# A change to a kernel

A Trainium2 kernel in raw Bass. Each change is traced through the code before it is run; then its result is given, and at the end why.

## The inputs

From the reference program:

~~~python
kernel_name = 'mk_decoder_postln_d2_seqx_r8_3a3897'
~~~

The reference program's inputs, by name, type and shape:

~~~text
x: float32 [32, 128, 128]
ctx_1024: float32 [32, 77, 128]
mask_Bx1x1xS2_if1: int32 [32, 1, 1, 77]
L0_attn_w_q: float32 [16, 64, 128]
L0_attn_w_k: float32 [16, 64, 128]
L0_attn_w_v: float32 [16, 64, 128]
L0_attn_w_o: float32 [128, 1024]
L0_xattn_Wq: float32 [128, 128]
L0_xattn_bq: float32 [128]
L0_xattn_Wk: float32 [128, 128]
L0_xattn_bk: float32 [128]
L0_xattn_Wv: float32 [128, 128]
L0_xattn_bv: float32 [128]
L0_xattn_Wo: float32 [128, 128]
L0_xattn_bo: float32 [128]
L0_xattn_w1: float32 [64, 3]
L0_xattn_b1: float32 [64]
L0_xattn_w2: float32 [64, 64]
L0_xattn_b2: float32 [64]
L0_xattn_w3: float32 [1, 64]
L0_xattn_b3: float32 [1]
L0_ffn_router_w: float32 [8, 128]
L0_ffn_expert_weights: float32 [8, 128, 128]
L1_attn_in_proj_w: float32 [512, 128]
L1_attn_conv_w: float32 [256, 1, 4]
L1_attn_conv_b: float32 [256]
L1_attn_x_proj_w: float32 [96, 256]
L1_attn_dt_proj_w: float32 [256, 64]
L1_attn_dt_proj_b: float32 [256]
L1_attn_A_log: float32 [256, 16]
L1_attn_D: float32 [256]
L1_attn_out_proj_w: float32 [128, 256]
L1_xattn_Wv: float32 [8, 8]
L1_xattn_Wk: float32 [8, 8]
L1_xattn_Wq: float32 [8, 8]
L1_xattn_Wo: float32 [128, 128]
L1_xattn_bo: float32 [128]
L1_ffn_gate_w: float32 [8, 128]
L1_ffn_w1: float32 [8, 128, 128]
L1_ffn_b1: float32 [8, 128]
L1_ffn_w2: float32 [8, 128, 128]
L1_ffn_b2: float32 [8, 128]
L1_ffn_w3: float32 [8, 128, 128]
L1_ffn_b3: float32 [8, 128]
L1_ffn_sw1: float32 [256, 128]
L1_ffn_sw2: float32 [256, 128]
L1_ffn_sw3: float32 [128, 256]
~~~

## The kernel

This version passes the check below. Parts that the changes do not touch are left out, as marked.

~~~python
from contextlib import ExitStack
import concourse.bass as bass
from concourse import mybir
F32 = mybir.dt.float32
BF16 = mybir.dt.bfloat16
I32 = mybir.dt.int32
ALU = mybir.AluOpType
ACT = mybir.ActivationFunctionType
X = mybir.AxisListType.X
P = 128
B = 32
G = 4
NG = B // G
W = G * P
SC = 77
# ... lines 16 to 18 left out
E = 8
DI, NS, DR, KC = 256, 16, 64, 4
# ... lines 21 to 28 left out
def tail_dve_variance(c, dve, n):
    dve.wait_ge(c.xs_loaded, (n + 1) * 16)
    dve.tensor_tensor(c.resid[:, :, :], c.y_bank[:, :].rearrange("p (j d) -> p j d", j=G), c.xs[:, :, :],
                      ALU.add).then_inc(c.resid_done, 1)
# ... lines 33 to 39 left out
    dve.tensor_scalar(c.var_eps[:, :], c.meanvar[:, :, 1], EPS, None, ALU.add).then_inc(c.var_done, 1)
def tail_dve_norm(c, dve, n):
# ... lines 42 to 45 left out
    for j in range(G):
        last = dve.tensor_scalar(c.ys[:, j, :], c.resid[:, j, :], c.meanvar[:, j, 0:1], c.rstd[:, j:j + 1],
                                 ALU.subtract, ALU.mult)
# ... lines 49 to 60 left out
        last = pe.transpose(bank[:, j * P:(j + 1) * P], c.ys[:, j, :], c.w["ident"][:, :])
    last.then_inc(c.y_transposed, 1)
def tail_act(c, act, n, bank):
# ... lines 64 to 67 left out
    act.activation(c.yTs[:, :], bank[:, :], ACT.Copy).then_inc(c.yT_copied, 1)
# ... lines 69 to 76 left out
def store_x(c, sp, n, g, target, target_T):
    sp.wait_ge(c.y_normed, n + 1)
    sp.dma_start(target[:, bass.ds(g * G, G), :], c.ys[:, :, :]).then_inc(c.y_stored, 16)
    if target_T is not None:
# ... lines 81 to 115 left out
def causal_attention(c, nc, stage):
# ... lines 117 to 141 left out
    with nc.Block() as block:
# ... lines 143 to 151 left out
        def _(pe):
# ... lines 153 to 205 left out
            def project_out(g, half):
                j = half // 2
                pe.wait_ge(outT_copied, g * (G * 2) + (half + 3))
                if half == 0:
                    pe.wait_ge(c.resid_done, g + n0 + 1)
                for m in range(4):
                    hp = 4 * (half % 2) + m
                    last = pe.matmul(c.y_bank[:, j * P:(j + 1) * P], heads_outT[:, half % 2, m, :],
                                     c.w["a_wo"][:, hp, :], start=(hp == 0), stop=(hp == 7))
                last.then_inc(outT_used, 1)
            with pe.Fori(0, NG) as g:
                project(g, 0, range(CH))
                for s in range(G * NQ + 5):
# ... lines 219 to 226 left out
                    if s >= 6 and s % 2 == 0:
                        project_out(g, (s - 6) // 2)
                tail_pe(c, pe, g + n0, outT_bank[0])
        @block.scalar
        def _(act):
            def copy_projection(g, j, chunks):
                for ch in chunks:
# ... lines 234 to 240 left out
                    src = proj_bank[ch % 2]
                    if ch < 4:
                        dst = (qT, kT)[ch // 2][:, r, 4 * (ch % 2):4 * (ch % 2) + 4, :]
                        act.activation(dst, src[:, :].rearrange("p (m t) -> p m t", m=4), ACT.Copy)\
                            .then_inc(proj_copied, 1)
                    else:
                        dst = v[:, r, 8 * (ch - 4):8 * (ch - 3), :]
                        act.activation(dst, src[:, :].rearrange("p (h d) -> p h d", h=8), ACT.Copy)\
                            .then_inc(proj_copied, 1)
            def exp(g, q):
                act.wait_ge(scores_shifted, g * (G * NQ) + (q + 1 + 2))
                act.activation(probs[:, q % 4, :, :], probs[:, q % 4, :, :], ACT.Exp, scale=float(AD) ** -0.5)\
                    .then_inc(probs_done, 1)
            def copy_probsT(g, q):
                act.wait_ge(transposed, g * (G * NQ) + (q + 1 + 4))
                act.wait_ge(pv_done, g * (G * NQ) + (q - 1 + 8))
                act.activation(probsT[:, q % 2, :, :], probsT_bank[:, :].rearrange("p (m t) -> p m t", m=4),
                               ACT.Copy).then_inc(probsT_copied, 1)
            def copy_outT(g, half):
                act.wait_ge(pv_done, g * (G * NQ) + (2 * half + 2 + 8))
                act.wait_ge(outT_used, g * (G * 2) + (half + 1))
                act.activation(heads_outT[:, half % 2, :, :], outT_bank[half % 2][:, :].rearrange("p (m t) -> p m t", m=4),
                               ACT.Copy).then_inc(outT_copied, 1)
# ... lines 264 to 277 left out
        def _(dve):
            def shift(g, q):
# ... lines 280 to 282 left out
                src = score_bank[q % 2][:, :].rearrange("p (m t) -> p m t", m=4)
                dve.tensor_reduce(row_max[:, q % 2, :], src, X, ALU.max)
                dve.drain()
                dve.tensor_tensor(probs[:, q % 4, :, :], src,
                                  row_max[:, q % 2, :].unsqueeze(2).broadcast_to([P, 4, P]),
                                  ALU.subtract).then_inc(scores_shifted, 1)
            def normalise(g, q):
                dve.wait_ge(probs_done, g * (G * NQ) + (q + 1))
                dve.tensor_reduce(row_sum[:, q % 2, :], probs[:, q % 4, :, :], X, ALU.add)
# ... lines 292 to 294 left out
                dve.tensor_tensor(probs[:, q % 4, :, :], probs[:, q % 4, :, :],
                                  row_inv[:, q % 2, :].unsqueeze(2).broadcast_to([P, 4, P]),
                                  ALU.mult).then_inc(normed, 1)
# ... lines 298 to 307 left out
def cross_attention(c, nc, stage):
# ... lines 309 to 311 left out
    NC = 4
    HC = XH // NC
# ... lines 314 to 338 left out
    ring_done, ring_free = sem(pre + "ring_done"), sem(pre + "ring_free")
# ... lines 340 to 345 left out
    if tempered:
        SCALE = XD ** -0.5
# ... lines 348 to 361 left out
    else:
        SCALE = float(P) ** -0.5
# ... lines 364 to 389 left out
    with nc.Block() as block:
# ... lines 391 to 396 left out
        def _(pool):
            def spread_keys(g, j):
                if j == 0:
                    pool.wait_ge(ring_free, k_free[0])
                pool.wait_ge(scores_done, g * G + (j + 1))
                pool.tensor_tensor(keys[:, j, :, :], k_sb[:, j, :].unsqueeze(1).broadcast_to([P, HC, SC]),
                                   own_head, ALU.mult).then_inc(keys_done, 1)
            def spread_values(g, j):
                block = v_spread[0:SC, j, :, :]
                own = bass.AP(block.tensor, block.offset, [block.ap[0], [HC * QF, NC], [QF + XD, HC], [1, XD]])
                src = v_sb[0:SC, j * P:(j + 1) * P].rearrange("p (q m d) -> p q m d", q=NC, m=HC)
                pool.wait_ge(pv_done, (g * G + (j + 1)) * NC)
                pool.tensor_tensor(own, src, v_bias[0:SC, :].rearrange("p (q m d) -> p q m d", q=NC, m=HC),
                                   ALU.add).then_inc(v_spread_done, 1)
            def scale(b, j):
# ... lines 412 to 414 left out
                pool.tensor_tensor(probs[:, j, :, :], raw[:, j, :, :],
                                   inv_t[:, j, :].unsqueeze(2).broadcast_to([P, XH, SC]),
                                   ALU.mult).then_inc(scaled, 1)
            def normalise(b, j):
                pool.wait_ge(sum_inverted, b * G + (j + 1))
                inverse = row_inv[:, j, :].unsqueeze(2).broadcast_to([P, XH, SC])
                pool.tensor_tensor(probs[:, j, :, :], probs[:, j, :, :], inverse, ALU.mult).then_inc(normed, 1)
            k_free = [None]
            def ahead(g, b, tail, base):
                if g is not None:
# ... lines 425 to 427 left out
                if tail is not None:
                    tail_pool(c, pool, tail + n0)
                if b is not None:
                    if tempered:
                        scale(b, 0)
                        scale(b, 1)
                    normalise(b, 0)
            def middle(g, b, base):
                if b is not None:
                    for j in range(1, G):
                        if tempered and j + 1 < G:
                            scale(b, j + 1)
                        normalise(b, j)
                if g is not None:
                    pool.wait_ge(ring_free, base + 2)
# ... lines 443 to 453 left out
        def _(pe):
            def entry(number):
                pe.wait_ge(ring_free, number + 1)
            def scores(g, j, base_q):
                if j == 0:
                    if tempered:
                        pe.wait_ge(ring_free, base_q + 3)
# ... lines 461 to 464 left out
                for q in range(NC):
                    out = score_banks[:, q, :, :]
                    if not tempered:
                        bias = key_bias[:, bass.ds(g * G + j, 1), :].broadcast_to([P, HC, SC])
                        pe.matmul(out, c.ident16[:, :], bias, start=True, stop=False)
# ... lines 470 to 492 left out
            def ahead(g, b, tail, base):
                if g is not None:
                    project(g, base)
                    scores(g, 0, base)
                if tail is not None:
                    tail_pe(c, pe, tail + n0, c.y_bank)
            def temperature_layer(g, k, base, order):
# ... lines 500 to 506 left out
                else:
                    pe.wait_ge(ring_free, base + order.index(f"mlp{k - 1}") + 3)
                    rows, weight, source = ((64, w["w1"], feats), (P, w["w2"], hidden1), (P, w["w3"], hidden2))[k - 1]
                    last = pe.matmul(out[0:rows, 0:G * XH], weight[:, :], source[:, :], start=True, stop=True)
# ... lines 511 to 521 left out
            def times_v(b, u, base, order):
# ... lines 523 to 526 left out
                pe.wait_ge(ring_free, base + (order.index(f"chunk{u}") + 3))
# ... lines 528 to 531 left out
            def project_out(b, j):
                pe.wait_ge(outT_copied, b * G + (j + 2))
                if j == 0:
                    pe.wait_ge(c.resid_done, b + n0 + 1)
                    if not c.last:
                        pe.wait_ge(c.yT_copied, b + n0 + 1)
                y = c.y_bank[:, j * P:(j + 1) * P]
                pe.matmul(y, heads_outT[:, j % 2, :], w["wo"][:, :], start=True, stop=False)
                pe.matmul(y, c.w["ones_row"][:, :], w["bo"][:, :], start=False, stop=True).then_inc(out_done, 1)
            def middle(g, b, base):
                order = middle_entries(g is not None, b is not None)
                for t in range(T + 3):
                    if g is not None and t in SCORES_AT:
# ... lines 545 to 547 left out
                    if b is not None:
# ... lines 549 to 552 left out
                        if t >= 6 and (t - 6) % NC == 0:
                            project_out(b, (t - 6) // NC)
# ... lines 555 to 561 left out
        def _(act):
            def first_exp(g, j):
                act.wait_ge(shift_done, g * G + (j + 2))
                act.wait_ge(sums_done, g * G + (j + 1))
                for power in (1, 2):
                    act.activation(exp1[:, j % 2, power - 1, :, :], raw[:, j, :, :], ACT.Exp,
                                   scale=power * SCALE).then_inc(exp1_done, 1)
            def exp(b, j):
                if tempered:
                    act.wait_ge(scaled, b * G + (j + 5))
                    act.activation(probs[:, j, :, :], probs[:, j, :, :], ACT.Exp, scale=0.5).then_inc(probs_done, 1)
                else:
                    act.wait_ge(shift_done, b * G + (j + 2))
                    act.wait_ge(pv_done, (b * G + (j + 1)) * NC)
                    act.activation(probs[:, j, :, :], raw[:, j, :, :], ACT.Exp, scale=SCALE).then_inc(probs_done, 1)
            def copy_queries(g, source, base):
                act.wait_ge(scores_done, g * G + 4)
                bias = w["bq"] if tempered else None
                for q in range(NC):
                    rows = slice(q * QF, (q + 1) * QF)
                    last = act.activation(q_quad[rows, q, :], source[rows, :], ACT.Identity,
                                          bias=bias[rows, 0:1] if tempered else 0.0)
                return last
            def ahead(g, b, tail, base):
                if g is not None:
# ... lines 587 to 589 left out
                    for i, name in enumerate(A_ENTRIES):
                        src = ring_bank[i % 2]
                        act.wait_ge(ring_done, base + (i + 1))
                        if name == "q":
                            act.activation(qT[:, :], src[:, :], ACT.Identity, bias=w["bq"][:, 0:1])
                            last = copy_queries(g, src, base)
                        elif name == "v":
                            act.wait_ge(v_spread_done, g * G + 1)
                            last = act.activation(v_sb[0:SC, :], src[0:SC, :], ACT.Copy)
                        else:
# ... lines 600 to 602 left out
                            last = act.activation(
                                k_sb[:, part:part + js, :], src[:, 0:js * SC].rearrange("p (j t) -> p j t", j=js),
                                ACT.Identity, bias=w["bk"][:, 0:1] if tempered else 0.0)
                        last.then_inc(ring_free, 1)
                if b is not None:
                    exp(b, 0)
                    exp(b, 1)
                if g is not None and tempered:
                    first_exp(g, 0)
                if tail is not None:
                    tail_act(c, act, tail + n0, c.y_bank)
            def temperature_layer(g, k, base, order):
                number = order.index(f"mlp{k}")
                src = ring_bank[number % 2]
                act.wait_ge(ring_done, base + (number + 1))
                out, rows, func, bias = ((feats, 3, ACT.Identity, w["feat_bias"]), (hidden1, 64, ACT.Gelu, w["b1"]),
                                         (hidden2, 64, ACT.Gelu, w["b2"]), (log_t, P, ACT.Identity, w["b3"]))[k]
                act.activation(out[:, :], src[0:rows, 0:G * XH], func, bias=bias[:, 0:1]).then_inc(ring_free, 1)
                if k == 3:
                    act.wait_ge(clipped, g + 1)
                    act.wait_ge(scaled, g * G + 4)
                    act.activation(inv_t[:, :, :].rearrange("p j h -> p (j h)"), clip_t[:, :], ACT.Exp, scale=-1.0)\
                        .then_inc(inv_t_ready, 1)
            def copy_chunk(b, u, base, order):
# ... lines 627 to 629 left out
                act.activation(probsT[0:SC, u % 2, :, :],
                               ring_bank[number % 2][0:SC, :].rearrange("p (m t) -> p m t", m=HC), ACT.Copy)\
                    .then_inc(ring_free, 1)
            def copy_outT(b, j):
                act.wait_ge(pv_done, (b * G + j) * NC + (NC + T))
                act.wait_ge(out_done, b * G + (j + 1))
                act.activation(heads_outT[:, j % 2, :], pv_bank[:, 0:P], ACT.Copy).then_inc(outT_copied, 1)
            def middle(g, b, base):
                order = middle_entries(g is not None, b is not None)
                for t in range(T + 3):
                    if f"mlp{t - MLP_AT}" in order:
                        temperature_layer(g, t - MLP_AT, base, order)
                    if b is not None:
# ... lines 643 to 648 left out
                    if g is not None and tempered and t - 2 in SCORES_AT:
                        first_exp(g, SCORES_AT.index(t - 2))
            ones_credit(act, [(ring_free, 2), (outT_copied, 1), (probs_done, 4)])
            act.wait_ge(zeros_set, 1)
            if not tempered:
                act.wait_ge(w_qk_done, 1)
                act.activation(w_qk[:, :], pv_bank[:, 0:P], ACT.Copy).then_inc(w_qk_copied, 1)
            run(act.Fori, ahead, middle)
        @block.vector
        def _(dve):
# ... lines 659 to 666 left out
            def sums(g, j):
                dve.wait_ge(exp1_done, (g * G + j) * 2 + 2)
                dve.tensor_reduce(sum1[:, j, :], exp1[:, j % 2, 0, :, :], X, ALU.add)
                dve.tensor_reduce(sum2[:, j, :], exp1[:, j % 2, 1, :, :], X, ALU.add).then_inc(sums_done, 1)
            def statistics(g):
                dve.tensor_reduce(qsum[:, :], qT[:, :].rearrange("p (j t) -> p j t", j=G), X, ALU.add)
                dve.tensor_reduce(ksum[:, :], k_sb[:, :, :], X, ALU.add)
                dve.drain()
                dve.reciprocal(inv1[:, :, :], sum1[:, :, :])
                dve.tensor_tensor(qk_sum[:, :], ksum[:, :], qsum[:, :], ALU.mult)
                dve.drain()
                dve.tensor_tensor(sum2[:, :, :], sum2[:, :, :], inv1[:, :, :], ALU.mult)
                dve.tensor_tensor(qk_heads[:, :, :], qk_sum[:, :].unsqueeze(2).broadcast_to([P, G, XH]),
                                  c.w["head_of"][:, :].unsqueeze(1).broadcast_to([P, G, XH]), ALU.mult)
                dve.drain()
                dve.tensor_tensor(sum2[:, :, :], sum2[:, :, :], inv1[:, :, :], ALU.mult).then_inc(feats_ready, 1)
            def clip(g, log_t_free):
                dve.wait_ge(ring_free, log_t_free)
                dve.tensor_scalar(clip_t[:, :], log_t[:, :], LOG_T_MIN, LOG_T_MAX, ALU.max, ALU.min)\
                    .then_inc(clipped, 1)
            def invert_sum(b, j):
                dve.wait_ge(probs_done, b * G + (j + 5))
                dve.tensor_reduce(row_sum[:, j, :], probs[:, j, :, :], X, ALU.add)
                dve.drain()
                dve.reciprocal(row_inv[:, j, :], row_sum[:, j, :]).then_inc(sum_inverted, 1)
            def ahead(g, b, tail, base):
                if tail is not None:
                    dve.wait_ge(out_done, tail * G + (G + 2))
                    tail_dve_variance(c, dve, tail + n0)
                if g is not None:
                    shift(g, 0)
                if tail is not None:
                    tail_dve_norm(c, dve, tail + n0)
                if b is not None:
                    invert_sum(b, 0)
                    invert_sum(b, 1)
            def middle(g, b, base):
                order = middle_entries(g is not None, b is not None)
                for j in range(G):
                    if g is not None and j + 1 < G:
                        shift(g, j + 1)
                    if b is not None and j + 2 < G:
                        invert_sum(b, j + 2)
                    if g is not None and tempered:
                        sums(g, j)
                if g is not None and tempered:
# ... lines 713 to 717 left out
            else:
                dve.wait_ge(mask_loaded, 16)
                dve.tensor_scalar(key_bias[:, :, :].rearrange("p b t -> p (b t)"), mask_int[:, :], 0, -1e20,
                                  ALU.is_equal, ALU.mult).then_inc(mask_ready, 1)
            run(dve.Fori, ahead, middle)
    memory.close()
class Router:
    def __init__(self, c, sb, sem, pre, weight):
        self.c, self.weight = c, weight
# ... lines 727 to 733 left out
    def pe(self, pe, g, bank):
        for j in range(G):
            last = pe.matmul(bank[:, j * E:(j + 1) * E], self.c.xTs[:, j * P:(j + 1) * P], self.weight[:, :],
# ... lines 737 to 741 left out
    def dve(self, dve, g, bank):
# ... lines 743 to 750 left out
        dve.tensor_reduce(self.total[:, :], self.probs[:, :, :], X, ALU.add)
# ... lines 752 to 754 left out
        dve.tensor_tensor(self.probs[:, :, :], self.probs[:, :, :],
                          self.inverse[:, :].unsqueeze(2).broadcast_to(wide), ALU.mult)
# ... lines 757 to 762 left out
        dve.tensor_tensor(self.equal[:, :, :, :], self.equal[:, :, :, :],
                          self.c.w["earlier"][:, :, :].unsqueeze(1).broadcast_to([P, G, E, E]), ALU.mult)
        dve.drain()
        dve.tensor_tensor(self.above[:, :, :, :], self.above[:, :, :, :], self.equal[:, :, :, :], ALU.add)
        dve.drain()
        dve.tensor_reduce(self.rank[:, :, :], self.above[:, :, :, :], X, ALU.add)
# ... lines 769 to 773 left out
        last = pe.matmul(out[:, j * P:(j + 1) * P], router.w[:, j, e:e + 1].broadcast_to([P, P]),
                         c.w["ident"][:, :], start=True, stop=True)
    return last
def linear_experts(c, nc, stage):
# ... lines 778 to 785 left out
    probs_w, bias = sb("e_probs_w", [P, G, E]), sb("e_bias", [P, G])
    w_done, scaled_done, used = sem("e_w_done"), sem("e_scaled_done"), sem("e_used")
    w_bank = [bank(1), bank(2)]
    with nc.Block() as block:
# ... lines 790 to 825 left out
        def _(dve):
            ones_credit(dve, [(scaled_done, 2), (used, R)])
            with dve.Fori(0, NG) as g:
                wide = [P, G, E]
                router.dve(dve, g, bank(0))
                dve.tensor_tensor(router.w[:, :, :], router.probs[:, :, :], router.chosen[:, :, :], ALU.mult)
                dve.drain()
                dve.tensor_reduce(top_sum[:, :], router.w[:, :, :], X, ALU.add)
                dve.drain()
                dve.tensor_scalar(top_sum[:, :], top_sum[:, :], 1e-6, None, ALU.add)
# ... lines 836 to 838 left out
                dve.tensor_tensor(router.w[:, :, :], router.w[:, :, :],
                                  router.inverse[:, :].unsqueeze(2).broadcast_to(wide), ALU.mult)\
                    .then_inc(router.routed, 1)
                dve.drain()
                dve.tensor_tensor(probs_w[:, :, :], router.probs[:, :, :], router.w[:, :, :], ALU.mult)
                for e in range(E):
# ... lines 845 to 848 left out
                    dve.tensor_tensor(scaled[:, e % R, :], w_bank[e % 2][:, :], c.xTs[:, :], ALU.mult)\
                        .then_inc(scaled_done, 1)
                dve.tensor_reduce(bias[:, :], probs_w[:, :, :], X, ALU.add)
                dve.drain()
                dve.wait_ge(c.xs_loaded, (g + n0 + 1) * 16)
                for j in range(G):
                    dve.tensor_scalar(c.xs[:, j, :], c.xs[:, j, :], bias[:, j:j + 1], None, ALU.add)
# ... lines 856 to 859 left out
def gated_experts(c, nc, stage):
# ... lines 861 to 864 left out
    NSH = 2
# ... lines 866 to 877 left out
    with nc.Block() as block:
# ... lines 879 to 886 left out
        def _(pe):
            def weight(g, s):
# ... lines 889 to 924 left out
            with pe.Fori(0, NG) as g:
# ... lines 926 to 928 left out
                for s in range(NI + 2):
# ... lines 930 to 933 left out
                    if NSH <= s + 1 < NI:
                        weight(g, s + 1)
# ... lines 936 to 942 left out
        def _(act):
            ones_credit(act, [(hidden_done, 2)])
            with act.Fori(0, NG) as g:
                router.act(act, g)
                for s in range(NI):
# ... lines 948 to 950 left out
                    bias = c.w["f_b1"][:, s - NSH:s - NSH + 1] if s >= NSH else 0.0
                    act.activation(hidden[:, s % 2, :], h_bank[s % 2][:, :], ACT.Silu, bias=bias)\
                        .then_inc(hidden_done, 1)
                    if s >= NSH:
                        act.wait_ge(gate_done, n + 3)
                        act.activation(gate[:, s % 2, :], gate_bank[s % 2][:, :], ACT.Identity,
                                       bias=c.w["f_b3"][:, s - NSH:s - NSH + 1]).then_inc(gate_copied, 1)
                tail_act(c, act, g + n0, out_bank)
        @block.vector
        def _(dve):
            def scale(g, s):
# ... lines 962 to 964 left out
                dve.scalar_tensor_tensor(scaled[:, e % 2, :], w_bank[e % 2][:, :], 0.0, c.xTs[:, :],
                                         ALU.max, ALU.mult).then_inc(scaled_done, 1)
            def mask(g, s):
                e = s - NSH
                dve.wait_ge(gate_copied, g * E + (e + 1))
                dve.scalar_tensor_tensor(gate[:, s % 2, :], w_bank[e % 2][:, :], 0.0, gate[:, s % 2, :],
                                         ALU.is_ge, ALU.mult).then_inc(masked, 1)
            def multiply(g, s):
                n = g * NI + s
                if s < NSH:
# ... lines 975 to 977 left out
                    dve.tensor_tensor(product[:, s % 2, :], gate_bank[s % 2][:, :], hidden[:, s % 2, :],
                                      ALU.mult).then_inc(product_done, 1)
# ... lines 980 to 984 left out
                dve.scalar_tensor_tensor(product[:, s % 2, :], out_bank[:, :], c.w["f_b2"][:, e:e + 1],
                                         gate[:, s % 2, :], ALU.add, ALU.mult).then_inc(product_done, 1)
            ones_credit(dve, [(gate_done, 2), (masked, 2), (product_done, 2), (summed, 2)])
            with dve.Fori(0, NG) as g:
                router.dve(dve, g, router_bank)
                dve.tensor_tensor(router.w[:, :, :], router.probs[:, :, :], router.chosen[:, :, :], ALU.mult)
                dve.drain()
                dve.scalar_tensor_tensor(router.w[:, :, :], router.chosen[:, :, :], -1.0, router.w[:, :, :],
                                         ALU.add, ALU.add).then_inc(router.routed, 1)
                for s in range(NI + 1):
                    if s > NSH:
                        mask(g, s - 1)
                    if NSH <= s + 1 < NI:
                        scale(g, s + 1)
# ... lines 999 to 1003 left out
def mamba(c, nc, stage):
# ... lines 1005 to 1008 left out
    TD = DI // P
    U = NS * TD
    R, RD, RC = 4, 8, 4
    L = P + 1
    BC = 2 * NS
# ... lines 1014 to 1016 left out
    padded = sb("m_padded", [P, TD, G, P + KC - 1])
    conv, u = sb("m_conv", [P, TD, W]), sb("m_u", [P, TD, W])
# ... lines 1019 to 1026 left out
    minus_a, diagonal = sb("m_minus_a", [P, TD, NS]), sb("m_diagonal", [P, TD, P])
# ... lines 1028 to 1033 left out
    ring_done, ring_free = sem("m_ring_done"), sem("m_ring_free")
# ... lines 1035 to 1047 left out
    def by_sequence(columns):
        return columns.rearrange("p (j t) -> p j t", j=G)
    def number(h, name):
        return h * NE + ENTRIES.index(name)
    def run(fori, front, group, tail):
# ... lines 1053 to 1057 left out
        tail(NG - 1)
    with nc.Block() as block:
        @block.sync
        def _(sp):
            sp_stage_ahead(c, sp, with_ctx=False)
        @block.gpsimd
        def _(pool):
            def add_linear(h):
                pool.wait_ge(lost_done, h + 1)
                pool.tensor_tensor(positive[:, :, :], positive[:, :, :], lost[:, :, :], ALU.subtract)\
                    .then_inc(linear_done, 1)
            def group(g, h, tail):
                for m in range(U):
                    n = m // TD
                    pool.wait_ge(scanned, g * U + (m + 1 + RD))
                    pool.wait_ge(c_copied, g * NS + (n + 2))
                    pool.wait_ge(summed, g * U + (m + 1))
                    pool.tensor_tensor(by_sequence(read[:, m % R, :]), unit(state, m % R),
                                       by_sequence(c_wide[:, n % RC, :]), ALU.mult).then_inc(read_done, 1)
                    if m == 5 and tail is not None:
                        tail_pool(c, pool, tail + n0)
                    if m == 28 and h is not None:
                        add_linear(h)
            for buffer in (padded, decay, drive, dt_in, parts):
                last = pool.memset(buffer[:], 0.0)
            last.then_inc(zeros_set, 1)
            run(pool.Fori, add_linear, group, lambda g: tail_pool(c, pool, g + n0))
        @block.tensor
        def _(pe):
            def entry(h, name, products):
                pe.wait_ge(ring_free, number(h, name) + 1)
                out = ring_bank[ENTRIES.index(name) % 2]
                for i, (rows, weights, operand) in enumerate(products):
                    last = pe.matmul(out[0:rows, :], weights, operand, start=(i == 0), stop=(i == len(products) - 1))
                    if name == "dt" and i == 0:
                        last.then_inc(c.xTs_used, 1)
                last.then_inc(ring_done, 1)
            def front_step(h, n):
                if n == 0:
                    pe.wait_ge(c.xTs_loaded, (h + n0 + 1) * 16)
                    for t in range(TD):
                        entry(h, f"in{t}", [(P, c.w["m_in"][:, t * P:(t + 1) * P], c.xTs[:, :])])
                for t in range(TD):
                    if n == 4 + t:
                        entry(h, f"z{t}", [(P, c.w["m_in"][:, (TD + t) * P:(TD + t + 1) * P], c.xTs[:, :])])
                if n == 7:
                    pe.wait_ge(u_done, h * TD + TD)
                    entry(h, "dt", [(DR, c.w["m_x_proj"][:, t, 0:DR], u[:, t, :]) for t in range(TD)])
                if n == 8:
                    entry(h, "bc", [(3 * BC, c.w["m_x_proj"][:, t, DR:DR + 3 * BC], u[:, t, :]) for t in range(TD)])
                if n == 9:
                    pe.wait_ge(ring_free, number(h, "dt") + 3)
                for t in range(TD):
                    if n == 9 + t:
                        entry(h, f"delta{t}", [(P, c.w["m_dt"][:, t * P:(t + 1) * P], dt_in[:, :])])
            def broadcast_b(g, n):
                pe.wait_ge(drive_done, (g * NS + n + 1) * 2)
                pe.matmul(b_bank[n % 2][:, :], part_rows[:, n:n + 1].broadcast_to([P, P]), parts[:, :],
                          start=True, stop=True).then_inc(b_done, 1)
            def broadcast_c(g, n):
                pe.wait_ge(c_copied, g * NS + (n + 1))
                pe.matmul(c_bank[:, :], part_rows[:, NS + n:NS + n + 1].broadcast_to([P, P]), parts[:, :],
                          start=True, stop=True).then_inc(c_done, 1)
            def project_out(g):
                pe.wait_ge(y_ready, g * TD + 4)
                pe.wait_ge(c.resid_done, g + n0 + 1)
                if not c.last:
                    pe.wait_ge(c.yT_copied, g + n0 + 1)
                for j in range(G):
                    for t in range(TD):
                        last = pe.matmul(c.y_bank[:, j * P:(j + 1) * P], y[:, t, j * P:(j + 1) * P],
                                         c.w["m_out"][:, t, :], start=(t == 0), stop=(t == TD - 1))
                last.then_inc(out_done, 1)
            def front(h):
                for n in range(NS):
                    front_step(h, n)
            def group(g, h, tail):
                pe.wait_ge(parts_ready, g + 1)
# ... lines 1136 to 1151 stand in the diff
                        pe.matmul(sum_bank[t][:, :], c.w["ident"][:, :], read[:, m % R, :],
# ... lines 1153 to 1159 stand in the diff
                tail_pe(c, pe, g + n0, c.y_bank)
            pe.wait_ge(zeros_set, 1)
            pe.wait_ge(setup_done, 1)
            run(pe.Fori, front, group, tail)
        @block.scalar
        def _(act):
            def taken(h, name):
                act.wait_ge(ring_done, number(h, name) + 1)
                return ring_bank[ENTRIES.index(name) % 2]
# ... lines 1169 to 1176 stand in the diff
                        act.activation(u[:, t, :], conv[:, t, :], ACT.Silu).then_inc(u_done, 1)
                    act.preload_act_table_set(LOG_EXP)
                    for t in range(TD):
                        act.wait_ge(gate_done, h + 1)
                        act.activation(z[:, t, :], taken(h, f"z{t}")[:, :], ACT.Copy).then_inc(ring_free, 1)
                if n == 10:
                    act.activation(dt_in[0:DR, :], taken(h, "dt")[0:DR, :], ACT.Copy).then_inc(ring_free, 1)
                    src = taken(h, "bc")
                    act.activation(high[:, :], src[0:3 * BC, :], ACT.Copy)
                    act.activation(bc[:, :], src[0:3 * BC, :], ACT.Copy).then_inc(ring_free, 1)
                if n == 13:
                    for t in range(TD):
                        src = taken(h, f"delta{t}")
                        bias = c.w["m_dt_bias"][:, t:t + 1]
                        act.activation(exp_v[:, t, :], src[:, :], ACT.Abs, bias=bias).then_inc(abs_done, 1)
                        act.activation(positive[:, t, :], src[:, :], ACT.Relu, bias=bias).then_inc(ring_free, 1)
                    act.wait_ge(abs_done, h * TD + TD)
                    act.activation(exp_v[:, :, :], exp_v[:, :, :], ACT.Exp, scale=-1.0).then_inc(exp_v_done, 1)
                if n == 13:
                    act.wait_ge(rest_done, h + 1)
                    act.activation(mid[:, :], rest[:, :], ACT.Copy).then_inc(mid_done, 1)
                if n == 15:
                    act.wait_ge(one_plus_done, h + 1)
                    act.activation(log_part[:, :, :], one_plus[:, :, :], ACT.Ln).then_inc(log_done, 1)
                if n == 15:
                    act.wait_ge(rest2_done, h + 1)
                    act.wait_ge(c_done, h * NS + 1)
                    for rows, part in ((slice(0, BC), high), (slice(BC, 2 * BC), mid), (slice(2 * BC, 3 * BC), rest2)):
                        last = act.activation(parts[rows, :], part[rows, :], ACT.Copy)
                    last.then_inc(parts_ready, 1)
            def front(h):
                for n in range(NS):
                    front_step(h, n)
            def copy_c(g, n):
                act.wait_ge(c_done, g * NS + (n + 2))
                act.wait_ge(read_done, (g * NS + n) * TD + 2)
                act.activation(c_wide[:, n % RC, :], c_bank[:, :], ACT.Copy).then_inc(c_copied, 1)
            def group(g, h, tail):
                act.wait_ge(delta_done, g + 1)
                for n in range(NS):
                    for t in range(TD):
                        m = n * TD + t
                        act.wait_ge(scanned, g * U + (m + 1))
                        act.activation(unit(decay, m % RD), by_sequence(delta[:, t, :]), ACT.Exp,
                                       scale=minus_a[:, t, n:n + 1]).then_inc(decay_done, 1)
                    if n >= 1:
                        copy_c(g, n - 1)
                    if n == 6 and tail is not None:
                        tail_act(c, act, tail + n0, c.y_bank)
                    if n == 8:
                        act.wait_ge(summed, g * U + 5)
                        act.wait_ge(y_ready, g * TD + 2)
                        act.activation(gate[:, :, :], z[:, :, :], ACT.Silu).then_inc(gate_done, 1)
                        if h is None:
                            act.preload_act_table_set(LOG_EXP)
                    if h is not None:
                        front_step(h, n)
                copy_c(g, NS - 1)
            act.preload_act_table_set(LOG_EXP)
            act.activation(minus_a[:, :, :], c.w["m_a_log"][:, :, :], ACT.Exp).then_inc(a_exp, 1)
            act.wait_ge(zeros_set, 1)
            act.wait_ge(setup_done, 1)
            ones_credit(act, [(ring_free, 2), (c_copied, 1), (gate_done, 1)])
            run(act.Fori, front, group, lambda g: tail_act(c, act, g + n0, c.y_bank))
# ... lines 1241 to 1260 stand in the diff
                if m == 20:
                    dve.wait_ge(ring_free, number(h, "bc") + 3)
                    dve.tensor_tensor(rest[:, :], bc[:, :], high[:, :], ALU.subtract).then_inc(rest_done, 1)
                if m == 25:
                    dve.wait_ge(exp_v_done, h + 1)
                    dve.tensor_scalar(one_plus[:, :, :], exp_v[:, :, :], 1.0, None, ALU.add).then_inc(one_plus_done, 1)
                if m == 26:
                    dve.wait_ge(mid_done, h + 1)
                    dve.tensor_tensor(rest2[:, :], rest[:, :], mid[:, :], ALU.subtract).then_inc(rest2_done, 1)
                if m == 27:
                    dve.wait_ge(one_plus_done, h + 1)
                    dve.scalar_tensor_tensor(lost[:, :, :], one_plus[:, :, :], -1.0, exp_v[:, :, :],
                                             ALU.add, ALU.subtract).then_inc(lost_done, 1)
            def make_delta(h):
                dve.wait_ge(linear_done, h + 1)
                dve.wait_ge(log_done, h + 1)
                dve.wait_ge(decay_done, h * U + 1)
                dve.tensor_tensor(delta[:, :, :], positive[:, :, :], log_part[:, :, :], ALU.add).then_inc(delta_done, 1)
            def make_du(h):
                dve.wait_ge(delta_done, h + 1)
                dve.tensor_tensor(du[:, :, :], delta[:, :, :], u[:, :, :], ALU.mult)
                dve.drain()
            def drive_unit(g, m):
                n, t = m // TD, m % TD
                dve.wait_ge(b_done, g * NS + (n + 1))
                dve.wait_ge(scanned, g * U + (m + 1 + RD - R))
                dve.tensor_tensor(unit(drive, m % R), by_sequence(b_bank[n % 2][:, :]), by_sequence(du[:, t, :]),
                                  ALU.mult).then_inc(drive_done, 1)
            def scan_unit(g, m):
                dve.wait_ge(decay_done, g * U + (m + 2))
                dve.wait_ge(drive_done, g * U + (m + 5))
                dve.wait_ge(read_done, g * U + (m + 1 + R))
                dve.tensor_tensor_scan(state[:, m % R, :], decay[:, m % RD, :], drive[:, m % R, :], 0.0,
                                       ALU.mult, ALU.add).then_inc(scanned, 1)
            def gated_output(g):
                for t in range(TD):
                    dve.wait_ge(summed, g * U + (U - TD + t + 5))
                    if t == 0:
                        dve.wait_ge(gate_done, g + 2)
# ... lines 1300 to 1306 stand in the diff
                    tail_dve_variance(c, dve, g + n0)
                if m == 9:
                    tail_dve_norm(c, dve, g + n0)
            def front(h):
                for m in range(U):
                    front_step(h, m)
                make_delta(h)
                make_du(h)
            def group(g, h, tail):
                drive_unit(g, 0)
                for m in range(U):
                    if m + 1 < U:
                        drive_unit(g, m + 1)
                    if m == U - 1 and h is not None:
                        make_delta(h)
                    scan_unit(g, m)
                    if h is not None:
                        front_step(h, m)
                    if tail is not None:
                        tail_step(tail, m)
                if h is not None:
                    make_du(h)
            def tail(g):
                for m in range(U):
                    tail_step(g, m)
            dve.wait_ge(a_exp, 1)
            dve.tensor_scalar(minus_a[:, :, :], minus_a[:, :, :], -1.0, None, ALU.mult)
            for t in range(TD):
                dve.tensor_scalar(diagonal[:, t, :], c.w["ident"][:, :], c.w["m_d"][:, t:t + 1], None, ALU.mult)
            dve.tensor_copy(part_rows[:, :], c.w["m_part_rows"][:, :]).then_inc(setup_done, 1)
            dve.wait_ge(zeros_set, 1)
            ones_credit(dve, [(drive_done, 4), (scanned, RD), (read_done, 2 * R), (summed, 4), (y_ready, 2), (out_done, 1),
                              (decay_done, 1), (c_done, 1)])
            run(dve.Fori, front, group, tail)
    memory.close()
KEPT = ["ident", "minus_half"]
EARLY = ["causal", "a_wq", "a_wk", "a_wv", "a_wo"]
WEIGHTS = {
    "ident": ([P, P], F32), "causal": ([P, P], F32), "minus_half": ([P, G], F32),
    "a_wq": ([P, AH * AD], F32), "a_wk": ([P, AH * AD], F32), "a_wv": ([P, AH * AD], F32),
    "a_wo": ([P, 8, P], F32),
    "earlier": ([P, E, E], F32), "e_router": ([P, E], F32), "e_experts": ([P, E, P], F32),
    "m_in": ([P, 2 * DI], F32), "m_conv": ([P, 2, KC], F32), "m_conv_bias": ([P, 2], F32),
    "m_x_proj": ([P, 2, DR + 6 * NS], F32), "m_part_rows": ([P, 2 * NS], F32), "m_dt": ([P, DI], F32), "m_dt_bias": ([P, 2], F32),
    "m_a_log": ([P, 2, NS], F32), "m_d": ([P, 2], F32), "m_out": ([P, 2, P], F32),
    "f_router": ([P, E], F32), "f_w1": ([P, E, P], F32), "f_w2": ([P, E, P], F32), "f_w3": ([P, E, P], F32),
    "f_b1": ([P, E], F32), "f_b2": ([P, E], F32), "f_b3": ([P, E], F32),
    "f_sw1": ([P, 2, P], F32), "f_sw2": ([P, 2, P], F32), "f_sw3": ([P, 2, P], F32),
    "ones_row": ([1, P], F32), "head_of": ([P, XH], F32),
    "own_head": ([P, 4], F32),
    "x0_wq": ([P, P], F32), "x0_wk": ([P, P], F32), "x0_wv": ([P, P], F32), "x0_wo": ([P, P], F32),
    "x0_bq": ([P, 1], F32), "x0_bk": ([P, 1], F32), "x0_bv": ([SC, P], F32), "x0_bo": ([1, P], F32),
    "x0_select": ([P, 3, 3], F32), "x0_feat_bias": ([3, 1], F32),
    "x0_w1": ([3, 64], F32), "x0_b1": ([64, 1], F32), "x0_w2": ([64, P], F32), "x0_b2": ([64, 1], F32),
    "x0_w3": ([64, P], F32), "x0_b3": ([P, 1], F32),
    "x1_wq": ([P, P], F32), "x1_wk": ([P, P], F32), "x1_wv": ([P, P], F32), "x1_wo": ([P, P], F32),
    "x1_bo": ([1, P], F32),
}
def decoder(nc, dram, out, stages=(0, 1, 2, 3, 4, 5)):
    c = Core()
    c.x_dram = dram["x"].rearrange("b p d -> p b d")
    c.xT_dram = dram["xT"]
    c.dram = dram
    c.out_dram = out.rearrange("b p d -> p b d")
    c.sem = nc.alloc_semaphore
    c.sb = lambda name, shape, dtype=F32: nc.alloc_sbuf_tensor(name, shape, dtype)
    psum = nc.alloc_psum_tensor("psum", [P, 8, 512], F32)
    c.psum = psum
    c.bank = lambda i: psum[:, i, :]
    c.y_bank = c.bank(7)
    early_memory = ExitStack()
    late = [name for name in WEIGHTS if name not in EARLY + KEPT]
    c.w = {name: c.sb("w_" + name, *WEIGHTS[name]) for name in KEPT + late}
    c.ident16, c.zeros16, c.causal16 = (c.sb(name, [P, n], BF16) for name, n in
# ... lines 1381 to 1424 left out
        c.last = stage == stages[-1]
# ... lines 1426 to 1434 left out
def block_diagonal(weight):
    import numpy as np
    out = np.zeros((P, P), weight.dtype)
    for h in range(XH):
        out[h * XD:(h + 1) * XD, h * XD:(h + 1) * XD] = weight
# ... lines 1440 to 1447 left out
def layouts(a):
# ... lines 1449 to 1451 left out
    d = {
# ... lines 1453 to 1463 left out
        "m_in": a["L1_attn_in_proj_w"].T, "m_conv": by_block(a["L1_attn_conv_w"][:, 0, :]),
        "m_conv_bias": by_block(a["L1_attn_conv_b"]),
        "m_x_proj": by_block(np.concatenate([a["L1_attn_x_proj_w"].T] + [a["L1_attn_x_proj_w"][DR:].T] * 2, 1)),
        "m_part_rows": ((token[:, None] % (2 * NS) == np.arange(2 * NS)[None, :]) & (token[:, None] < 6 * NS)).astype(f32),
# ... lines 1468 to 1507 left out
~~~

## The check

Each version is built for the chip and then run in the instruction-level simulator with its race detector on. The run must end, and the outputs must be finite and agree with the reference within bounds. A version can fail by a data race, a semaphore race, a deadlock, NaN or inf, wrong values, a read of memory that it has not written, or a refusal by the build. The simulator fills memory that was never written with NaN and refuses most reads of bytes that still belong to an earlier tile. The race detector takes semaphore waits and drains, with what follows from them, as order. Queue order serves between TensorE's matmuls and transposes, except in the row-tile case below; on another engine it does not order a compute instruction's write after an earlier compute instruction's read, whatever the distance. It also counts as data races, when nothing orders them, two engines on one PSUM bank and 32-partition quadrant, reads included; two matmuls from different row tiles of one tiling mode into one bank and quadrant; and two Pool instructions in which different Q7 cores both read or both write the same 16 partitions, the cores being counted from each operand's start partition. A wait on an engine's compute instruction covers its earlier compute instructions. Most reads of SBUF or PSUM bytes last written under another tensor's name are refused, padding included.

## Change 1, to the kernel above

~~~diff
--- before.py
+++ after.py
@@ -1136,16 +1136,17 @@
                 broadcast_b(g, 0)
                 broadcast_c(g, 0)
                 broadcast_b(g, 1)
-                if tail is not None:
-                    project_out(tail)
+                if h is not None:
+                    front_step(h, 0)
+                broadcast_c(g, 1)
                 pe.wait_ge(y_ready, g * TD + 2)
                 for t in range(TD):
                     pe.matmul(sum_bank[t][:, :], diagonal[:, t, :], u[:, t, :], start=True, stop=False)
                 for n in range(NS):
                     if n + 2 < NS:
                         broadcast_b(g, n + 2)
-                    if n + 1 < NS:
-                        broadcast_c(g, n + 1)
+                    if n + 2 < NS:
+                        broadcast_c(g, n + 2)
                     for t in range(TD):
                         m = n * TD + t
                         pe.wait_ge(read_done, g * U + (m + 1 + 2 * R))
@@ -1153,7 +1154,9 @@
                                   start=False, stop=(n == NS - 1)).then_inc(summed, 1)
                     if n == 5 and tail is not None:
                         tail_pe(c, pe, tail + n0, c.y_bank)
-                    if h is not None:
+                    if n == 0 and tail is not None:
+                        project_out(tail)
+                    if n > 0 and h is not None:
                         front_step(h, n)
             def tail(g):
                 project_out(g)
@@ -1169,8 +1172,10 @@
             def front_step(h, n):
                 if n == 3:
                     for t in range(TD):
-                        act.activation(padded[:, t, :, KC - 1:], by_sequence(taken(h, f"in{t}")[:, :]), ACT.Copy)\
-                            .then_inc(ring_free, 1)
+                        src = taken(h, f"in{t}")
+                        act.activation(conv[:, t, :], src[:, :], ACT.Identity, scale=c.w["m_conv"][:, t, KC - 1:KC],
+                                       bias=c.w["m_conv_bias"][:, t:t + 1])
+                        act.activation(padded[:, t, :, KC - 1:], by_sequence(src[:, :]), ACT.Copy).then_inc(ring_free, 1)
                 if n == 8:
                     for t in range(TD):
                         act.wait_ge(conv_done, h * TD + (t + 1))
@@ -1241,20 +1246,17 @@
         @block.vector
         def _(dve):
             def tap(h, k, t):
-                if k == 0:
+                if k == 1:
                     dve.wait_ge(ring_free, number(h, f"in{t}") + 3)
                 first = KC - 1 - k
                 src = padded[:, t, :, first:first + P]
                 out = by_sequence(conv[:, t, :])
                 weight = c.w["m_conv"][:, t, first:first + 1]
-                if k == 0:
-                    last = dve.tensor_scalar(out, src, weight, c.w["m_conv_bias"][:, t:t + 1], ALU.mult, ALU.add)
-                else:
-                    last = dve.scalar_tensor_tensor(out, src, weight, out, ALU.mult, ALU.add)
+                last = dve.scalar_tensor_tensor(out, src, weight, out, ALU.mult, ALU.add)
                 if k == KC - 1:
                     last.then_inc(conv_done, 1)
             def front_step(h, m):
-                if 4 <= m < 4 + KC * TD:
+                if 6 <= m < 4 + KC * TD:
                     tap(h, (m - 4) // TD, m % TD)
                     if m % TD == TD - 1:
                         dve.drain()
@@ -1300,7 +1302,7 @@
                         dve.wait_ge(out_done, g + 1)
                     dve.tensor_tensor(y[:, t, :], sum_bank[t][:, :], gate[:, t, :], ALU.mult).then_inc(y_ready, 1)
             def tail_step(g, m):
-                if m == 1:
+                if m == 0:
                     gated_output(g)
                 if m == 5:
                     dve.wait_ge(out_done, g + 2)
~~~

### Trace

1. Hunks in order.
   - PE `group` prologue: `project_out(tail)` is removed, and `front_step(h, 0)` and `broadcast_c(g, 1)` are added. This touches ring_bank, c_bank, ring_free and c_copied.
   - PE loop: `broadcast_c(g, n + 1)` becomes `broadcast_c(g, n + 2)`.
   - PE loop end: `project_out(tail)` runs at n == 0, and `front_step` only for n > 0. y_bank and out_done are touched.
   - ACT `front_step` n == 3: a new Identity writes `conv[:, t, :]` from the ring bank, scaled by `m_conv[..., KC-1]` with the conv bias.
   - DVE `tap`: k = 0 is dropped, the ring_free wait moves to k == 1, and taps run for m in 6..11.
   - DVE `tail_step`: `gated_output` moves from m == 1 to m == 0.

2. ACT Identity value. The old k = 0 had first = KC - 1 = 3, so src = padded[..., 3:131], which is exactly what ACT stores from the ring bank, with weight index 3. The new `scale=c.w["m_conv"][:, t, KC - 1:KC]` and the same bias give the same product plus bias. `conv` is [P, TD, W] and src is [P, W]. Scale and bias are [P, 1] operands, which ScalarE accepts, as is a PSUM source.

3. conv ordering. Does tap k = 1 see ACT's write? It waits `ring_free, number(h, in t) + 3`. With credit 2 that is t + 1 frees in this h, and the increment sits on the padded copy after Identity, so both are covered. Taps: m = 6,7 give k = 1; m = 8,9 give k = 2; m = 10,11 give k = 3 with conv_done. A drain follows each odd m.
   Does ACT's new write race with its own Silu read of conv from h - 1? Silu raises u_done; PE waits `u_done, h * TD + TD` before "dt"; ACT at n == 10 waits ring_done for "dt". That precedes the next n == 3, so the write is ordered.

4. Who orders ACT's first read of m_conv after its load? The weight waits are in omitted lines. ACT waits `setup_done` from DVE, which previously read m_conv with no later printed wait, so nothing printed points to a fault.

5. `front_step(h, 0)` early. Entry in0 waits ring_free >= 8h + 1, which is 8h - 1 frees, and in1 waits 8h frees. All come from ACT's n == 13 of the preceding front. The xTs load cannot have depended on this group's DVE m = 9: drive 10 needs broadcast_b 5, which followed the old place. No cycle appears.

6. `gated_output` at m == 0. It waits for all 32 sums of tail, gate_done tail + 2 (tail's gate plus credit) and out_done tail + 1 (project_out(tail - 1) plus credit). All are from the previous group. PE's `y_ready, g * TD + 2` then opens. PE iteration 0 needs reads 0 and 1, hence scan 1, which comes after DVE m = 0; that works. `project_out(tail)` then waits y_ready 2*tail + 4, already met. DVE m = 5 waits out_done tail + 2, supplied at the end of PE iteration 0, before broadcast_b(3) in iteration 1.

7. broadcast_c numbers. Prologue 0 and 1, loop n = 0..13 gives 2..15: sixteen in all. c_bank is protected by `pe.wait_ge(c_copied, g * NS + (n + 1))`. c_copied holds credit 1, so broadcast_c(g, k) requires copy_c(g, k - 1). ACT's parts write waits c_done >= 16h + 1, i.e. all sixteen of the preceding group, and b(15) still precedes c(15), so parts is safe.

8. Now the lookahead against ACT's program order. copy_c(g, k) runs in ACT iteration k + 1. PE iteration n issues broadcast_c(n + 2), needing copy_c(n + 1), made in ACT iteration n + 2.
   - First trip, n = 0: needs copy_c(1) in ACT iteration 2. The decays to m = 5 wait scanned 32g + 6, credit 8, so only 32g - 2 scans are needed. Open.
   - n = 2: needs copy_c(3) in ACT iteration 4, after ACT front_step 3. That needs in0 and in1, sent in the prologue. Open.
   - n = 7: needs copy_c(8) in ACT iteration 9, after front_step 8. z0 and z1 left PE at n = 4 and 5, and conv_done comes at DVE m = 11, whose drive 12 needs b(6) from PE iteration 4. This part opens.
   - n = 13: needs copy_c(14), made in ACT iteration 15 before that iteration's front_step. Open.

9. What else sits in ACT between iterations? `if n == 6 and tail is not None: tail_act(...)`, placed after `copy_c(g, 5)` in iteration 6. tail_act copies `bank[:, :]` (y_bank) to yTs, which must follow the transposes ending in `last.then_inc(c.y_transposed, 1)`. Those are in tail_pe, which PE calls at `if n == 5 and tail is not None`, after the broadcasts and sums of iteration 5.
   PE iteration 5 starts with broadcast_b(7), needing drives to m = 11, then broadcast_c(g, 7), which waits c_copied >= 16g + 8. The value after copy_c(g, 5) is 1 + 16g + 6 = 16g + 7. The missing one is copy_c(g, 6), in ACT iteration 7.
   So PE waits for ACT iteration 7; ACT in iteration 6 waits for transposes that PE issues only later in iteration 5.

10. Can any other increment raise c_copied? The printed sources are the credit of 1 and copy_c. Before the change PE iteration 5 issued broadcast_c(g, 6), needing copy_c(g, 5), which precedes tail_act in iteration 6, so that order had exactly enough slack. The wait inside tail_act is in omitted lines 64 to 67. An early return for `c.last` could avoid it, but mamba has `if not c.last: pe.wait_ge(c.yT_copied, ...)` and its weights are named L1, with stages up to 5 following, so it normally runs as a non-last stage. Without a wait on y_transposed the passing kernel would race on y_bank.

11. First occurrence: the first group has tail None and gets through. The second, with tail = 0, holds the cycle on every schedule, since both queues keep program order. DVE and Pool starve behind them.

12. Weighing: the conv move, the gated output and the moved project_out hold. The second broadcast of lookahead crosses tail_act and closes a PE–ACT cycle in the first group with a tail. No earlier race was found. The forecast is a deadlock.

Verdict before the run: it deadlocks (chance of passing: 5 in 100).

### Result

The version deadlocked.

~~~text
DeadlockException: Deadlock detected!
simulate(): machine quiescent with 7 timeline(s) still parked — deadlock:
  Core 0: ACT waits for PE, PE waits for ACT.
  The program has branches, so an instruction said to be still to come may never run.
  Core 0: ACT is stuck at I-9059 (FusedRegOps, just before kernel.py:68): y_transposed (Sem106) is 25 and must be >= 26. PE I-4590 (Matmult, kernel.py:61) would add 1, but comes 8 instructions after I-4577, where PE is stuck; 5 more instructions would add to it.
  Core 0: PE is stuck at I-4577 (Matmult, kernel.py:1119): m_c_copied (Sem174) is 23 and must be >= 24. ACT I-5170 (Activation, kernel.py:1218) adds 1 on each pass of its loop, and ACT is stuck in that loop at I-9059; 31 more instructions would add to it.
  Core 0: DVE is stuck at I-6150 (EventSemaphore, just before kernel.py:1295): m_decay_done (Sem175) is 47 and must be >= 48. ACT I-5147 (Activation, kernel.py:1225) adds 1 on each pass of its loop, and ACT is stuck in that loop at I-9059; 63 more instructions would add to it.
  Core 0: PL is stuck at I-3967 (EventSemaphore, just before kernel.py:1075): m_c_copied (Sem174) is 23 and must be >= 24. ACT I-5170 (Activation, kernel.py:1218) adds 1 on each pass of its loop, and ACT is stuck in that loop at I-9059; 31 more instructions would add to it.
  Core 0: SP is stuck at I-9023 (FusedRegOps, just before kernel.py:82): yT_copied (Sem108) is 25 and must be >= 26. ACT I-5278 (Activation, kernel.py:68) would add 1, but comes 1 instruction after I-9059, where ACT is stuck; 5 more instructions would add to it.
~~~

## Trying a fix

Step 9 found it: PE at m_c_copied 23 of 24 is `broadcast_c(g, 7)`, ACT at y_transposed 25 of 26 is `tail_act`. The repair tried here puts `copy_c(g, 6)` before that wait; moving `tail_act` one iteration later does so and keeps the lookahead.

~~~diff
--- before.py
+++ after.py
@@ -1227,5 +1227,5 @@
                     if n >= 1:
                         copy_c(g, n - 1)
-                    if n == 6 and tail is not None:
+                    if n == 7 and tail is not None:
                         tail_act(c, act, tail + n0, c.y_bank)
                     if n == 8:
~~~

ACT iteration 7 runs `copy_c(g, 6)` first, so c_copied reaches 16g + 8 and PE can finish iteration 5 with `tail_pe`. PE iteration 6 then needs `copy_c(g, 7)` from ACT iteration 8, beyond the tail. Decays 14 and 15 need only eight scans. `project_out` needs `yT_copied` only in the next group. The left-out store waits and anything hidden behind the first tail, such as a race on `conv`, are the remaining risk. Chance of passing: 87 in 100.

The patched version passed the check.

The run confirms that the order of PE and ACT now closes without a deadlock; the patched version was not run on a chip. The patch cures the fault and keeps the full `broadcast_c` lookahead. It gives up only the earlier place of `tail_act` in ACT's program. The conv, `gated_output` and `project_out` hunks passed together, and none was tested alone.

## Why change 1 failed

The rule comes from the code and the message: each queue stops at an unmet wait, so two queues that each hold the other's missing increment behind a wait never move. Before the change, PE iteration 5 issued c(6), needing only 16g + 7, supplied by `copy_c(g, 5)` ahead of `tail_act`. The Trainium skill's page "Debugging Trainium Hangs" names unsatisfiable semaphore waits as a cause of hangs, so a chip would hang too.

The trace in hindsight. The forecast of a deadlock was right. Step 9 decided it, and step 11's choice of the group with tail = 0 matches the message. Step 10 rested on left-out lines for the wait in `tail_act`; the message settles it, with ACT stuck on y_transposed. Step 4 rested on unseen weight loads; the patched version keeps the new ACT read of m_conv and passed, so the checker found no fault there. The same pass supports the conv, `gated_output` and `project_out` steps in the simulator.

To carry over. When a producer's lookahead into a single buffer grows by one, recount which copy each wait needs, and check that no call between those copies on the copying engine waits for work the producer issues later.
